# A change to a kernel

A Trainium2 kernel in raw Bass. Each change is traced through the code before it is run; then its result is given, and at the end why.

## The inputs

From the reference program:

~~~python
kernel_name = 'mk_adaln_ffn_d1_seqx_r4_045ed9'
_drawn_inputs = setup_inputs
def setup_inputs(seed: int=0):
    np.random.seed(seed)
    _w = jnp.asarray
    def _rec_inputs():
        import jax
        import jax.numpy as jnp
        _rk = jax.random.key(seed)
        x = -1.394e-06 + 0.9999 * jax.random.normal(jax.random.fold_in(_rk, 1), (64, 64, 512), jnp.float32)
        _lenS = 64 - jax.random.randint(jax.random.fold_in(_rk, 7), (64,), 0, max(1, 64 // 4) + 1, jnp.int32)
        _lenS2 = 64 - jax.random.randint(jax.random.fold_in(_rk, 8), (64,), 0, max(1, 64 // 4) + 1, jnp.int32)
        cond_2048 = -0.00499425 + 1.0058 * jax.random.normal(jax.random.fold_in(_rk, 11), (64, 512), jnp.float32)
        return (x, cond_2048)
    x, cond_2048 = _rec_inputs()
    def _L0_cond_setup():
        import jax, jax.numpy as jnp
        import numpy as np
        B, T, D = (16, 128, 512)
        key = jax.random.key(seed)
        k0, k1, k2, k3 = jax.random.split(key, 4)
        scale = 1.0 / np.sqrt(D)
        return {'initial_state': jax.random.normal(k0, (B, D), jnp.float32), 'inputs': jax.random.normal(k1, (B, T, D), jnp.float32), 'W_ih': jax.random.normal(k2, (D, 3 * D), jnp.float32) * scale, 'W_hh': jax.random.normal(k3, (D, 3 * D), jnp.float32) * scale, 'b_ih': jnp.zeros((3 * D,), jnp.float32), 'b_hh': jnp.zeros((3 * D,), jnp.float32)}
    _L0_cond_all = _L0_cond_setup()
    _L0_cond_in = {k: v for k, v in _L0_cond_all.items() if k in ('W_ih', 'W_hh', 'b_ih', 'b_hh')}
    del _L0_cond_all
    def _L0_ffn_setup():
        import jax, jax.numpy as jnp
        import numpy as np
        EPS = 1e-07
        def per_token_quant_int8(x, eps=EPS):
            absmax = jnp.max(jnp.abs(x), axis=-1, keepdims=True)
            scale = jnp.maximum(absmax, eps) / 127.0
            q = jnp.clip(jnp.round(x / scale), -128, 127).astype(jnp.int8)
            return (q, scale)
        key = jax.random.key(seed)
        k1, k2, k3, k4 = jax.random.split(key, 4)
        B, S, IN, OUT = (4, 1024, 512, 512)
        x = jax.random.normal(k1, (B, S, IN), dtype=jnp.float32)
        weight = jax.random.randint(k2, (OUT, IN), -127, 128, dtype=jnp.int32).astype(jnp.int8)
        w_scale = jax.random.uniform(k3, (OUT, 1), dtype=jnp.float32) * 0.01 + 0.0001
        bias = jax.random.normal(k4, (OUT,), dtype=jnp.float32)
        return {'x': x, 'weight': weight, 'w_scale': w_scale, 'bias': bias}
    _L0_ffn_all = _L0_ffn_setup()
    _L0_ffn_in = {k: v for k, v in _L0_ffn_all.items() if k in ('weight', 'w_scale', 'bias')}
    del _L0_ffn_all
    return {'x': x, 'cond_2048': cond_2048, 'L0_cond_W_ih': _L0_cond_in['W_ih'], 'L0_cond_W_hh': _L0_cond_in['W_hh'], 'L0_cond_b_ih': _L0_cond_in['b_ih'], 'L0_cond_b_hh': _L0_cond_in['b_hh'], 'L0_ffn_weight': _L0_ffn_in['weight'], 'L0_ffn_w_scale': _L0_ffn_in['w_scale'], 'L0_ffn_bias': _L0_ffn_in['bias']}
def setup_inputs(seed=0):
    import zlib
    import numpy as np
    out = dict(_drawn_inputs(seed))
    spreads = {'L0_cond_b_ih': (0.0, 0.1), 'L0_cond_b_hh': (0.0, 0.1)}
    factors = {}
    for name, (base, spread) in spreads.items():
        noise = np.random.default_rng([zlib.crc32(name.encode()), seed]).standard_normal(out[name].shape)
        drawn = base * np.exp(spread * noise) if base else spread * noise
        out[name] = jnp.asarray(drawn.astype(out[name].dtype))
    for name, factor in factors.items():
        out[name] = (out[name] * factor).astype(out[name].dtype)
    return out
~~~

## The kernel

This version passes the check below. Parts that the changes do not touch are left out, as marked.

~~~python
from contextlib import ExitStack
import concourse.bass as bass
from concourse import mybir
def gru_int8_kernel(nc, x_cols, x, h0, W_ih, W_hh_rz, W_hh_n, biases, weight_t, w_scale, ffn_bias, out):
    F32, F32R = mybir.dt.float32, mybir.dt.float32r
    BF16, F16 = mybir.dt.bfloat16, mybir.dt.float16
    I8, I32 = mybir.dt.int8, mybir.dt.int32
    ALU, ACT = mybir.AluOpType, mybir.ActivationFunctionType
    AXIS_X = mybir.AxisListType.X
    B, T, D = x.shape
    P = 128
    K = D // P
    HALF = D // 2
    G = 3 * D
    RZ = 2 * HALF
    PAIRS = T // 2
    BODY = 4
    TRIPS = T // BODY
    FILL = 2
    W_LAST = TRIPS - 3
    PLAIN = 2
    PIECES = [(k, i) for k in range(K) for i in range(3)]
    RING = BODY
    N0 = 2 * RZ
    EPS, QMAX = 1e-7, 127.0
    MAGIC = 1.5 * 2.0 ** 23
    ctx = ExitStack()
    with ctx:
        def sb(name, shape, dt=F32):
            return ctx.enter_context(nc.sbuf_tensor(name, shape, dt))
        def bank(name):
            return ctx.enter_context(nc.psum_tensor(name, [P, 512], F32))
        def sem(name):
            return ctx.enter_context(nc.semaphore(name))
# ... lines 35 to 41 left out
        bias_all = sb("bias_all", [P, 4 * HALF])
# ... lines 43 to 69 left out
        x_raw = sb("x_raw", [P, 2, K, P])
# ... lines 71 to 73 left out
        bias_rows = gi[0:2, 1].rearrange("p t c -> p (t c)")
# ... lines 75 to 96 left out
        tail_ffn16 = sb("tail_ffn16", [P, 2, HALF], F16)
        ps_rz, ps_n, ps_hT = bank("ps_rz"), bank("ps_n"), bank("ps_hT")
        ps_gi = [bank("ps_gi_rz0"), bank("ps_gi_rz1"), bank("ps_gi_n")]
        ps_gi_d, ps_ffn = bank("ps_gi_d"), bank("ps_ffn")
        inv_cols = ps_hT[:, 2 * P:3 * P]
        def gi_bank(p, i):
            if isinstance(p, int) and p == 1 and i < 2:
                return (ps_ffn, ps_gi_d)[i]
            return ps_gi[i]
        gate = ps_n[:, HALF:]
        wih_loaded = [sem(f"wih_loaded{piece}") for piece in range(len(PIECES))]
        whh_rz_loaded = [sem(f"whh_rz_loaded{i}") for i in range(K)]
        whh_n_loaded = [sem(f"whh_n_loaded{j}") for j in range(2)]
        biases_loaded, h0_loaded = sem("biases_loaded"), sem("h0_loaded")
        ffn_consts_loaded, w8_loaded = sem("ffn_consts_loaded"), sem("w8_loaded")
        zeroed, ident_ready = sem("zeroed"), sem("ident_ready")
        warm_ready, x0_lo_ready = sem("warm_ready"), sem("x0_lo_ready")
        ones_ready = sem("ones_ready")
        biases_ready, ffn_w_ready = sem("biases_ready"), sem("ffn_w_ready")
        biases_spread, table_ready = sem("biases_spread"), sem("table_ready")
        wih_hi_ready, wih_lo_ready = sem("wih_hi_ready"), sem("wih_lo_ready")
        x_loaded = [sem("x_loaded0"), sem("x_loaded1")]
        x0_loaded = [sem("x0_loaded0"), sem("x0_loaded1")]
        x0_hi_ready = sem("x0_hi_ready")
        x_hi_ready, x_lo_ready = sem("x_hi_ready"), sem("x_lo_ready")
        gi_done = [sem(f"gi_done{i}") for i in range(3)]
        gi_used = [sem(f"gi_used{i}") for i in range(3)]
        rz_done, n_done = sem("rz_done"), sem("n_done")
        rz_pre_ready, rz_ready = sem("rz_pre_ready"), sem("rz_ready")
        hn_b_ready, r_hn_ready = sem("hn_b_ready"), sem("r_hn_ready")
        n_pre_ready, n_ready = sem("n_pre_ready"), sem("n_ready")
        omz_ready, zh_ready = sem("omz_ready"), sem("zh_ready")
        omz_n_ready, h_ready = sem("omz_n_ready"), sem("h_ready")
        hT_done, hT_ready = sem("hT_done"), sem("hT_ready")
        absmax_ready, absmax_other_ready = sem("absmax_ready"), sem("absmax_other_ready")
# ... lines 132 to 151 left out
        n1_done, n2_done = sem("n1_done"), sem("n2_done")
        p1_sum_ready = sem("p1_sum_ready")
        u2_ready, u2_step_ready = sem("u2_ready"), sem("u2_step_ready")
        u3_ready, v_ready = sem("u3_ready"), sem("v_ready")
        c11_taken, c12_taken, c21_taken, c22_taken = sem("c11_taken"), sem("c12_taken"), sem("c21_taken"), sem("c22_taken")
        n1_taken, n2_taken = sem("n1_taken"), sem("n2_taken")
        x_tok_loaded = [sem("x_tok_loaded0"), sem("x_tok_loaded1")]
        y_stored = [sem("y_stored0"), sem("y_stored1")]
        def wait(eng, semaphore, count):
            if not (isinstance(count, int) and count <= 0):
                eng.wait_ge(semaphore, count)
        LAST = PAIRS - 1
        WARM = 4
        def is_step(t, which):
            return isinstance(t, int) and t == which
        HEADS = [slice(0, B), slice(B, P)]
        def is_wino(trip):
            return not isinstance(trip, int) or trip <= W_LAST
        def after_wino(trip):
            return not isinstance(trip, int) or 0 < trip <= W_LAST + 1
        def has_bias_in_psum(t):
            return isinstance(t, int) and t >= T - 2
        def gi_count(p, i):
            return p + 1 if p < PLAIN else p - (LAST - 1) + PLAIN + (1 if i < 2 else 0)
        def is_pair(p):
            return not isinstance(p, int) or 0 <= p < PAIRS
        def steps(eng, body):
            for trip in range(FILL):
                body(trip)
            with eng.Fori(FILL, TRIPS - 2) as trip:
                body(trip)
            for trip in range(TRIPS - 2, TRIPS):
                body(trip)
        x_steps = x.rearrange("b t d -> t b d")
        out_steps = out.rearrange("b t d -> t b d")
        def finish_y(eng, p, s):
            if is_pair(p):
                eng.wait_ge(acc_scaled_ready, p + 1)
                if isinstance(p, int) and p == 0:
                    eng.wait_ge(ffn_consts_loaded, 32)
                wait(eng, y_ready, p)
                eng.tensor_tensor(ffn16[:], acc_scaled[:], fbias_row[:], ALU.add).then_inc(ffn16_ready, 1)
                eng.wait_ge(ffn16_ready, p + 1)
                eng.wait_ge(x_tok_loaded[s], 16 * (p - s) + 32)
                wait(eng, y_stored[s], 16 * (p - s))
                eng.tensor_tensor(y_tok[:, s], x_tok[:, s], ffn16[:], ALU.add).then_inc(y_ready, 1)
        block = ctx.enter_context(nc.Block())
        @block.sync
        def _(sp):
            def load_x(p, s):
                if is_pair(p):
                    if isinstance(p, int) and p == 2:
                        sp.wait_ge(x0_lo_ready, 2)
                    else:
                        wait(sp, x_hi_ready, p - 2)
                        wait(sp, x_lo_ready, p - 2)
                    sp.dma_start(x_raw[:, s].rearrange("p k n -> p (k n)"),
                                 x_cols[bass.ds(p, 1)].rearrange("a p m -> (a p) m")
                                 ).then_inc(x_loaded[s], 16)
            def load_x_tok(p, s):
                if is_pair(p):
                    wait(sp, y_ready, p - 1)
                    for t2 in range(2):
                        sp.dma_start(x_tok[t2 * B:(t2 + 1) * B, s], x_steps[bass.ds(2 * p + t2, 1)]
                                     ).then_inc(x_tok_loaded[s], 16)
            def store_y(p, s):
                if is_pair(p):
                    sp.wait_ge(y_ready, p + 1)
                    for t2 in range(2):
                        sp.dma_start(out_steps[bass.ds(2 * p + t2, 1)], y_tok[t2 * B:(t2 + 1) * B, s]
                                     ).then_inc(y_stored[s], 16)
            def load_x0(part):
                sp.dma_start(x_raw[:, 0, 2 * part:2 * part + 2].rearrange("p k n -> p (k n)"),
                             x_cols[0, :, 2 * part * P:(2 * part + 2) * P]).then_inc(x0_loaded[part], 16)
            load_x0(0)
            for piece, (k, i) in enumerate(PIECES):
                sp.dma_start(wih[:, i, k], W_ih[i, k]).then_inc(wih_loaded[piece], 16)
                if piece == 1:
                    load_x0(1)
                if piece == 9:
                    load_x(1, 1)
            sp.wait_ge(wih_loaded[7], 16)
            sp.dma_start(h[:, 0], h0[:]).then_inc(h0_loaded, 16)
            for i in range(K):
                sp.dma_start(whh_rz[:, i], W_hh_rz[i]).then_inc(whh_rz_loaded[i], 16)
            for j in range(2):
                sp.dma_start(whh_n[:, 2 * j:2 * j + 2].rearrange("p k n -> p (k n)"), W_hh_n[j]).then_inc(whh_n_loaded[j], 16)
# ... lines 239 to 245 left out
            def body(trip):
                if isinstance(trip, int) and trip == W_LAST + 1:
                    sp.wait_ge(n1_done, W_LAST + 1)
                    for half, rows in enumerate(HEADS):
                        cols = slice(half * HALF, (half + 1) * HALF)
                        sp.dma_start(wscale_half[rows], w_scale[cols].rearrange("n a -> a n").broadcast_to([B, HALF])
                                     ).then_inc(halves_loaded, 16)
                        sp.dma_start(fbias_half[rows], ffn_bias[cols].rearrange("(a n) -> a n", a=1
                                                                                ).broadcast_to([B, HALF])
                                     ).then_inc(halves_loaded, 16)
                        for i in range(2):
                            sp.dma_start(tail_x[rows, i], x_steps[T - 2 + i, :, cols]).then_inc(tail_x_loaded, 16)
                if is_wino(trip):
                    load_x_tok(2 * trip - 1, 1)
                    if isinstance(trip, int) and trip == 0:
                        sp.wait_ge(s_ready, 4)
                    load_x(2 * trip + 4, 0)
# ... lines 263 to 284 left out
        def _(pool):
# ... lines 286 to 289 left out
            def split_x_lo(p, s):
                if is_pair(p):
                    pool.wait_ge(x_hi_ready, p)
                    pool.tensor_tensor(x_lo[:, s], x_raw[:, s], x_hi[:, s].bitcast(F32), ALU.subtract
                                       ).then_inc(x_lo_ready, 1)
            def make_t(i):
                a, b = ((b12, b11), (b22, b11), (b22, b12), (b21, b22))[i]
                pool.tensor_tensor(t_raw[i], a, b, ALU.subtract).then_inc(t_ready, 1)
# ... lines 298 to 306 left out
            def make_s(p, nth):
                pool.wait_ge(x_loaded[0], 8 * p)
                pool.wait_ge(x_loaded[1], 8 * p + 16)
                wait(pool, p3_done, nth)
                a11, a12, a21, a22 = x_raw[:, 0, 0:2], x_raw[:, 0, 2:4], x_raw[:, 1, 0:2], x_raw[:, 1, 2:4]
                pool.tensor_tensor(s_raw[S3], a11, a21, ALU.subtract).then_inc(s_ready, 1)
                pool.tensor_tensor(s_raw[S1], a21, a22, ALU.add).then_inc(s_ready, 1)
                pool.wait_ge(s_ready, 4 * nth + 2)
                pool.tensor_tensor(s_raw[S2], s_raw[S1], a11, ALU.subtract).then_inc(s_ready, 1)
                pool.wait_ge(s_ready, 4 * nth + 3)
                pool.tensor_tensor(s_raw[S4], a12, s_raw[S2], ALU.subtract).then_inc(s_ready, 1)
            def split_s_lo(i, count):
                pool.wait_ge(s_hi_ready, count)
                pool.tensor_tensor(s_lo[:, i], s_raw[i], s_hi[:, i].bitcast(F32), ALU.subtract).then_inc(s_lo_ready, 1)
# ... lines 321 to 342 left out
            def body(trip):
                for s in range(BODY):
                    t = BODY * trip + s
                    pair, ps = 2 * trip + s // 2, s // 2
                    if is_wino(trip) and s == 2:
                        pool.wait_ge(u2_ready, trip + 1)
                        pool.wait_ge(tok_biases_ready, 1)
                        pool.tensor_tensor(u2_step, u2, bias_step, ALU.add).then_inc(u2_step_ready, 1)
                    wait(pool, h_ready, t)
                    pool.wait_ge(rz_ready, t + 1)
                    pool.tensor_tensor(zh[:], rz[:, HALF:RZ], h[:, s % 2], ALU.mult).then_inc(zh_ready, 1)
                    pool.tensor_scalar(omz[:], rz[:, HALF:RZ], -1.0, 1.0, ALU.mult, ALU.add
                                       ).then_inc(omz_ready, 1)
                    if is_wino(trip):
# ... lines 357 to 365 left out
            pool.wait_ge(tail_acc_ready, 1)
            pool.tensor_tensor(tail_scaled[:], tail_acc[:], wscale_half[:], ALU.mult).then_inc(tail_scaled_ready, 1)
            pool.wait_ge(tail_scaled_ready, 1)
            pool.tensor_tensor(tail_ffn16[:, 0], tail_scaled[:], fbias_half[:], ALU.add).then_inc(tail0_ffn16_ready, 1)
            pool.wait_ge(tail0_ffn16_ready, 1)
            pool.tensor_tensor(tail_y[:, 0], tail_x[:, 0], tail_ffn16[:, 0], ALU.add).then_inc(tail0_y_ready, 1)
            pool.wait_ge(last_ffn16_ready, 1)
            pool.wait_ge(x_tok_loaded[0], 16 * (LAST - 1) + 32)
            pool.wait_ge(y_stored[0], 16 * (LAST - 1))
            pool.tensor_tensor(y_tok[:, 0], x_tok[:, 0], ffn16[:], ALU.add).then_inc(last_y_ready, 1)
        @block.scalar
        def _(act):
            act.dma_start(bias_rows, biases[:]).then_inc(biases_loaded, 16)
            act.wait_ge(ones_ready, 1)
            act.activation(inv_wide[:, 0:1], ones[:, 0:1], ACT.Sigmoid).then_inc(table_ready, 1)
            def split_x_hi(p, s, nth=0):
                if is_pair(p):
                    if isinstance(p, int) and p <= PLAIN:
                        wait(act, gi_done[2], p - 1)
                    elif s == 0:
                        act.wait_ge(n1_done, (p - PLAIN) // 2 if isinstance(p, int) else nth)
                    else:
                        act.wait_ge(n2_done, nth + 1)
                    act.wait_ge(x_loaded[s], 8 * (p - s) + 16 * s)
                    act.activation(x_hi[:, s], x_raw[:, s], ACT.Copy).then_inc(x_hi_ready, 1)
            def copy_qT(i, bank_):
                act.wait_ge(tail_qT_done, i + 1)
                act.activation(tail_qT[:, i].rearrange("p j n -> p (j n)"), bank_[:, 0:HALF], ACT.Copy, bias=-MAGIC
                               ).then_inc(tail_qT_ready, 1)
            def copy_hT(t_next, slot):
                act.wait_ge(hT_done, t_next + 1)
                act.activation(hT[:, slot].rearrange("p k b -> p (k b)"), ps_hT[:, 0:2 * P], ACT.Copy
                               ).then_inc(hT_ready, 1)
            for piece, (k, i) in enumerate(PIECES):
                if piece in (0, 2):
                    part = slice(piece, piece + 2)
                    act.wait_ge(x0_loaded[piece // 2], 16)
                    act.activation(x_hi[:, 0, part], x_raw[:, 0, part], ACT.Copy).then_inc(x0_hi_ready, 1)
                act.wait_ge(wih_loaded[piece], 16)
                act.activation(wih_hi[:, k, i * RZ:(i + 1) * RZ], wih[:, i, k], ACT.Copy).then_inc(wih_hi_ready, 1)
                if piece == 9:
                    split_x_hi(1, 1)
            def split_t_hi(i, count):
                act.wait_ge(t_ready, count)
                act.activation(t_hi[:, i], t_raw[i], ACT.Copy).then_inc(t_hi_ready, 1)
            def split_s_hi(nth):
                for i, count in ((S3, 1), (S1, 2), (S2, 3), (S4, 4)):
                    act.wait_ge(s_ready, 4 * nth + count)
                    act.activation(s_hi[:, i], s_raw[i], ACT.Copy).then_inc(s_hi_ready, 1)
            copy_hT(0, 0)
            split_t_hi(T3, 1)
            act.wait_ge(biases_ready, 2)
            for half, tile in enumerate((bias_first, bias_step)):
                for rows in HEADS:
                    act.activation(tile[rows], bias_rzn[HEADS[half], 0:RZ], ACT.Copy).then_inc(tok_biases_copied, 1)
            split_t_hi(T1, 2)
            def body(trip):
                for s in range(BODY):
# ... lines 424 to 429 left out
                    act.wait_ge(rz_pre_ready, t + 1)
                    act.activation(rz[:], ps_rz[:], ACT.Sigmoid).then_inc(rz_ready, 1)
                    if is_step(t, 0):
                        split_x_hi(2, 0)
# ... lines 434 to 464 left out
            steps(act, body)
        @block.vector
        def _(dve):
            dve.memset(warm[:], 1.0).then_inc(warm_ready, 1)
            dve.memset(ones[:], 1.0).then_inc(ones_ready, 1)
            for piece, (k, i) in enumerate(PIECES):
                if piece in (0, 2):
                    part = slice(piece, piece + 2)
                    dve.wait_ge(x0_hi_ready, piece // 2 + 1)
                    dve.tensor_tensor(x_lo[:, 0, part], x_raw[:, 0, part], x_hi[:, 0, part].bitcast(F32), ALU.subtract
                                      ).then_inc(x0_lo_ready, 1)
                if piece == 2:
                    dve.wait_ge(biases_spread, 2)
                    dve.tensor_copy(bias_all[:, 0:RZ], ps_rz[:]).then_inc(biases_ready, 1)
                    dve.tensor_copy(bias_all[:, RZ:], ps_n[:]).then_inc(biases_ready, 1)
                cols = slice(i * RZ, (i + 1) * RZ)
                dve.wait_ge(wih_hi_ready, piece + 1)
                dve.tensor_tensor(wih_lo[:, k, cols], wih[:, i, k], wih_hi[:, k, cols].bitcast(F32), ALU.subtract
                                  ).then_inc(wih_lo_ready, 1)
            dve.wait_ge(biases_ready, 2)
            def take_gi(p, ps, i):
                if not is_pair(p):
                    return
                dve.wait_ge(gi_done[i], gi_count(p, i))
                for t2 in range(2):
                    tok = slice(t2 * B, (t2 + 1) * B)
                    for half in ((i,) if i < 2 else (0, 1)):
                        rows = slice(half * B, (half + 1) * B)
                        cols = slice(0, RZ) if i < 2 else slice(RZ, 3 * HALF)
                        src = gi_bank(p, i)[tok, 0:RZ] if i < 2 else gi_bank(p, i)[tok, half * HALF:(half + 1) * HALF]
                        last = dve.tensor_tensor(gi[rows, ps, t2, cols], src, bias_rzn[rows, cols], ALU.add)
                last.then_inc(gi_used[i], 1)
            def take_n(bank_, ps, done, count, taken):
                dve.wait_ge(done, count)
                for t2 in range(2):
                    for half in range(2):
                        rows = slice(half * B, (half + 1) * B)
                        last = dve.tensor_tensor(gi[rows, ps, t2, RZ:], bank_[t2 * B:(t2 + 1) * B, half * HALF:(half + 1) * HALF],
                                                 bias_rzn[rows, RZ:], ALU.add)
                last.then_inc(taken, 1)
            def take_rz(bank_, addend, half, ps, t2):
                tok, rows = slice(t2 * B, (t2 + 1) * B), slice(half * B, (half + 1) * B)
                return dve.tensor_tensor(gi[rows, ps, t2, 0:RZ], bank_[tok], addend[tok], ALU.add)
            def take_c11(nth):
                dve.wait_ge(p2_done, nth + 1)
                for t2 in range(2):
                    last = take_rz(ps_gi[0], p1_sum, 0, 0, t2)
                last.then_inc(c11_taken, 1)
            def take_c12(nth):
                dve.wait_ge(p3_done, nth + 1)
                dve.wait_ge(v_ready, nth + 1)
                for t2 in range(2):
                    last = take_rz(ps_gi[1], v, 1, 0, t2)
                last.then_inc(c12_taken, 1)
            def take_c21(nth):
                dve.wait_ge(p4_done, nth + 1)
                dve.wait_ge(u3_ready, nth + 1)
                for t2 in range(2):
                    last = take_rz(ps_gi[0], u3, 0, 1, t2)
                last.then_inc(c21_taken, 1)
            def take_c22(nth):
                dve.wait_ge(v_ready, nth + 1)
                for t2 in range(2):
                    last = take_rz(ps_gi_d, v, 1, 1, t2)
                last.then_inc(c22_taken, 1)
            def take_p1(nth):
                dve.wait_ge(p1_done, nth + 1)
                dve.wait_ge(tok_biases_ready, 1)
                dve.tensor_tensor(p1_sum, ps_gi[0][:], bias_first, ALU.add).then_inc(p1_sum_ready, 1)
            def make_u2(nth):
                dve.wait_ge(p6_done, nth + 1)
                dve.wait_ge(p1_sum_ready, nth + 1)
                dve.tensor_tensor(u2, ps_gi[1][:], p1_sum, ALU.add).then_inc(u2_ready, 1)
            def make_u3(nth):
                dve.wait_ge(p7_done, nth + 1)
                dve.wait_ge(u2_step_ready, nth + 1)
                dve.tensor_tensor(u3, ps_gi_d[:], u2, ALU.add).then_inc(u3_ready, 1)
            def make_v(nth):
                dve.wait_ge(p5_done, nth + 1)
                dve.wait_ge(u2_step_ready, nth + 1)
                dve.tensor_tensor(v, ps_gi[2][:], u2_step, ALU.add).then_inc(v_ready, 1)
            def split_t_lo(i, count):
                dve.wait_ge(t_hi_ready, count)
                dve.tensor_tensor(t_lo[:, i], t_raw[i], t_hi[:, i].bitcast(F32), ALU.subtract).then_inc(t_lo_ready, 1)
# ... lines 549 to 578 left out
            def row_max(u, buf, t2, ps):
                if not isinstance(u, int) or u >= 0:
                    own, other = slice(t2 * B, (t2 + 1) * B), slice((1 - t2) * B, (2 - t2) * B)
                    dve.wait_ge(h_ready, u + 1)
                    dve.tensor_reduce(absmax[:], h[:, buf], AXIS_X, ALU.max, apply_absolute_value=True
                                      ).then_inc(absmax_ready, 1)
                    dve.wait_ge(absmax_ready, u + 1)
                    dve.tensor_scalar(absmax_other[own], absmax[other], EPS, None, ALU.max
                                      ).then_inc(absmax_other_ready, 1)
                    dve.wait_ge(absmax_other_ready, u + 1)
                    dve.tensor_scalar(scale[own, ps], absmax[own], absmax_other[own], 1.0 / QMAX, ALU.max, ALU.mult
                                      ).then_inc(scale_ready, 1)
            def invert(p, ps, rows, u, nth):
                if is_pair(p):
                    dve.wait_ge(scale_ready, u + 1)
                    wait(dve, inv_wide_ready, nth)
                    dve.reciprocal(inv[rows], scale[rows, ps]).then_inc(inv_ready, 1)
            def tail_step(i):
                buf = (T - 1 + i) % 2
                dve.wait_ge(h_ready, T - 1 + i)
                dve.tensor_reduce(tail_absmax[:, i], h[:, buf], AXIS_X, ALU.max, apply_absolute_value=True
                                  ).then_inc(tail_absmax_ready, 1)
# ... lines 601 to 637 left out
            def scale_acc(p, ps):
                if is_pair(p):
                    dve.wait_ge(ffn_done, p + 1)
                    if isinstance(p, int) and p == 0:
                        dve.wait_ge(ffn_consts_loaded, 32)
                    wait(dve, ffn16_ready, p)
                    dve.scalar_tensor_tensor(acc_scaled[:], ps_ffn[:], scale[:, ps], wscale_row[:],
                                             ALU.mult, ALU.mult).then_inc(acc_scaled_ready, 1)
            for i in range(3):
                take_gi(0, 0, i)
            def body(trip):
                for s in range(BODY):
# ... lines 650 to 692 left out
                    if has_bias_in_psum(t):
                        dve.wait_ge(rz_ready, t + 1)
                        dve.tensor_tensor(gate, ps_n[:, 0:HALF], rz[:, 0:HALF], ALU.mult).then_inc(r_hn_ready, 1)
                    else:
                        dve.tensor_tensor(gate, ps_n[:, 0:HALF], bias_hn, ALU.add
                                          ).then_inc(hn_b_ready, 1)
                        dve.wait_ge(hn_b_ready, t + 1)
                        dve.wait_ge(rz_ready, t + 1)
                        dve.tensor_tensor(gate, gate, rz[:, 0:HALF], ALU.mult).then_inc(r_hn_ready, 1)
# ... lines 702 to 716 left out
                    dve.wait_ge(zh_ready, t + 1)
                    dve.tensor_tensor(h[:, (s + 1) % 2], gate, zh[:], ALU.add).then_inc(h_ready, 1)
                    if isinstance(t, int) and t == 1:
                        dve.wait_ge(w8_loaded, 16)
# ... lines 721 to 728 left out
            dve.wait_ge(last_acc_ready, 1)
            dve.tensor_tensor(ffn16[:], ps_ffn[:], fbias_row[:], ALU.add).then_inc(last_ffn16_ready, 1)
            dve.wait_ge(halves_loaded, 64)
            dve.wait_ge(tail_ffn_done, 2)
            dve.scalar_tensor_tensor(ps_rz[:, 0:HALF], ps_rz[:, 0:HALF], tail_scale[:, 1], wscale_half[:],
                                     ALU.mult, ALU.mult).then_inc(tail1_acc_ready, 1)
            dve.wait_ge(tail1_acc_ready, 1)
            dve.tensor_tensor(tail_ffn16[:, 1], ps_rz[:, 0:HALF], fbias_half[:], ALU.add).then_inc(tail1_ffn16_ready, 1)
            dve.wait_ge(tail1_ffn16_ready, 1)
            dve.wait_ge(tail_x1_ready, 1)
            dve.tensor_tensor(tail_y[:, 1], ps_gi_d[:, HALF:], tail_ffn16[:, 1], ALU.add).then_inc(tail1_y_ready, 1)
        @block.tensor
        def _(pe):
            PARTS = ((x_hi, wih_hi), (x_lo, wih_hi), (x_hi, wih_lo))
            def gi_matmuls(p, ps, i, k_range):
                if not is_pair(p):
                    return
                if k_range[0] == 0:
                    if p == LAST - 1:
                        pe.wait_ge((c21_taken, c12_taken, n2_taken)[i], W_LAST + 1 + (i == 2))
                    elif gi_bank(p, i) is ps_gi[i]:
                        wait(pe, gi_used[i], gi_count(p, i) - 1)
                    pe.wait_ge(x_lo_ready, p)
                cols = slice(i * RZ, (i + 1) * RZ)
                for k in k_range:
                    for part, (xs, ws) in enumerate(PARTS):
                        last = pe.matmul(gi_bank(p, i)[:], xs[:, ps, k], ws[:, k, cols],
                                         start=(k == 0 and part == 0), stop=(k == K - 1 and part == 2))
                if k_range[-1] == K - 1:
                    last.then_inc(gi_done[i], 1)
            def transpose_h(t_next, buf):
                for j in range(2):
                    last = pe.transpose(ps_hT[:, j * P:(j + 1) * P], h[:, buf, j * P:(j + 1) * P], ident[:])
                last.then_inc(hT_done, 1)
            chunks = [(j, half, 2 * half + j) for j in range(2) for half in range(2)]
            def hn_bias(t_next):
                pe.wait_ge(h_ready, t_next)
                for half in range(2):
                    pe.matmul(ps_n[half * B:(half + 1) * B, 0:HALF], ident[:, half * B:half * B + 1].broadcast_to([P, B]), bias_hn,
                              start=True, stop=False)
            def h_products(slot, first, biased=False):
                for i, (j, kh, k) in enumerate(chunks):
                    if first:
                        pe.wait_ge(whh_rz_loaded[i], 16)
                    for half in range(2):
                        last = pe.matmul(ps_rz[half * B:(half + 1) * B, :], hT[:, slot, 2 * j + kh],
                                         whh_rz[:, i, half * RZ:(half + 1) * RZ], start=(i == 0), stop=(i == K - 1))
                last.then_inc(rz_done, 1)
                for i, (j, kh, k) in enumerate(chunks):
                    if first and i % 2 == 0:
                        pe.wait_ge(whh_n_loaded[i // 2], 16)
                    for half in range(2):
                        last = pe.matmul(ps_n[half * B:(half + 1) * B, 0:HALF], hT[:, slot, 2 * j + kh],
                                         whh_n[:, i, half * HALF:(half + 1) * HALF],
                                         start=(i == 0 and not biased), stop=(i == K - 1))
                last.then_inc(n_done, 1)
            def transpose_inv(p):
                if is_pair(p):
                    pe.wait_ge(inv_wide_ready, p + 1)
                    pe.transpose(inv_cols, inv_wide[:], ident[:]).then_inc(inv_cols_done, 1)
            def ffn_products(p):
                if is_pair(p):
                    pe.wait_ge(q_ready, p + 1)
                    wait(pe, acc_scaled_ready, p)
                    for i, (j, kh, k) in enumerate(chunks):
                        last = pe.matmul(ps_ffn[:], q[:, 2 * j + kh], ffn_w[:, k], start=(i == 0), stop=(i == K - 1))
                    last.then_inc(ffn_done, 1)
            def keep_clock(n):
                for _ in range(n):
                    pe.matmul(ps_gi[0][:], warm[:, 0:P], warm[:], start=True, stop=True)
            def transpose_tail_q(i, bank_):
                pe.wait_ge(tail_rounded_ready, i + 1)
                for j in range(2):
                    last = pe.transpose(bank_[:, j * P:(j + 1) * P], tail_rounded[:, i, j * P:(j + 1) * P], ident[:])
                last.then_inc(tail_qT_done, 1)
            def tail_products(i, bank_):
                pe.wait_ge(tail_qT_ready, i + 1)
                for n, (j, kh, k) in enumerate(chunks):
                    for half in range(2):
                        last = pe.matmul(bank_[half * B:(half + 1) * B, 0:HALF], tail_qT[:, i, j, kh * B:(kh + 1) * B],
                                         ffn_w[:, k, half * HALF:(half + 1) * HALF], start=(n == 0), stop=(n == K - 1))
                last.then_inc(tail_ffn_done, 1)
            def late_fill(t):
# ... lines 812 to 822 left out
                    gi_matmuls(LAST, 1, 0, range(2))
                elif t == T - 4:
                    ffn_products(LAST - 3)
                    gi_matmuls(LAST, 1, 0, range(3, K))
                    gi_matmuls(LAST, 1, 1, range(2))
                elif t == T - 3:
                    transpose_inv(LAST - 2)
                    gi_matmuls(LAST, 1, 1, range(3, K))
                    gi_matmuls(LAST, 1, 2, range(K - 1))
                elif t == T - 2:
                    ffn_products(LAST - 2)
                    pe.wait_ge(gi_used[0], PLAIN + 2)
                    keep_clock(4)
                    transpose_inv(LAST - 1)
                    keep_clock(2)
                else:
                    pe.wait_ge(gi_used[1], PLAIN + 2)
                    transpose_tail_q(0, ps_gi[1])
                    ffn_products(LAST - 1)
                    pe.wait_ge(gi_used[2], PLAIN + 1)
                    tail_products(0, ps_gi[2])
                    keep_clock(4)
            def later_fill(t):
                if t == T - 7:
                    gi_matmuls(LAST - 1, 0, 1, range(1, 2))
                elif t == T - 6:
                    gi_matmuls(LAST - 1, 0, 2, range(1, 2))
                elif t == T - 5:
                    gi_matmuls(LAST, 1, 0, range(2, 3))
                elif t == T - 4:
                    gi_matmuls(LAST, 1, 1, range(2, 3))
                elif t == T - 3:
                    gi_matmuls(LAST, 1, 2, range(K - 1, K))
                else:
                    keep_clock(3)
            def product(bank_, a_hi, a_lo, w_hi, w_lo, first, final):
                for part, (xs, ws) in enumerate(((a_hi, w_hi), (a_lo, w_hi), (a_hi, w_lo))):
                    last = pe.matmul(bank_[:], xs, ws, start=(first and part == 0), stop=(final and part == 2))
                return last
            def by_w(bank_, a, c, k, col, first, final):
                cols = slice(col * RZ, (col + 1) * RZ)
                return product(bank_, x_hi[:, a, c], x_lo[:, a, c], wih_hi[:, k, cols], wih_lo[:, k, cols], first, final)
            def by_t(bank_, a_hi, a_lo, i, c, first, final):
                return product(bank_, a_hi, a_lo, t_hi[:, i, c], t_lo[:, i, c], first, final)
            def p1(trip, c):
                if c == 0:
                    if after_wino(trip):
                        pe.wait_ge(c21_taken, trip)
                    else:
                        pe.wait_ge(gi_used[0], PLAIN)
                    pe.wait_ge(x_lo_ready, 2 * trip + 2)
                last = by_w(ps_gi[0], 0, c, c, 0, c == 0, c == 1)
                if c == 1:
                    last.then_inc(p1_done, 1)
            def p2(trip, c):
                if c == 0:
                    pe.wait_ge(p1_sum_ready, trip + 1)
                last = by_w(ps_gi[0], 0, 2 + c, 2 + c, 0, c == 0, c == 1)
                if c == 1:
                    last.then_inc(p2_done, 1)
            def p6(trip, c):
                if c == 0:
                    if after_wino(trip):
                        pe.wait_ge(c12_taken, trip)
                    else:
                        pe.wait_ge(gi_used[1], PLAIN)
                        pe.wait_ge(t_lo_ready, 2)
                    pe.wait_ge(s_lo_ready, 4 * trip + 2)
                last = by_t(ps_gi[1], s_hi[:, S2, c], s_lo[:, S2, c], T2, c, c == 0, c == 1)
                if c == 1:
                    last.then_inc(p6_done, 1)
            def p7(trip, c):
                if c == 0 and after_wino(trip):
                    pe.wait_ge(c22_taken, trip)
                last = by_t(ps_gi_d, s_hi[:, S3, c], s_lo[:, S3, c], T3, c, c == 0, c == 1)
                if c == 1:
                    last.then_inc(p7_done, 1)
            def p4(trip, c):
                if c == 0:
                    pe.wait_ge(c11_taken, trip + 1)
                    pe.wait_ge(x_lo_ready, 2 * trip + 3)
                    if not after_wino(trip):
                        pe.wait_ge(t_lo_ready, 4)
                last = by_t(ps_gi[0], x_hi[:, 1, 2 + c], x_lo[:, 1, 2 + c], T4, c, c == 0, c == 1)
                if c == 1:
                    last.then_inc(p4_done, 1)
            def p5(trip, c):
                if c == 0:
                    pe.wait_ge(n2_taken, trip + 1)
                    pe.wait_ge(s_lo_ready, 4 * trip + 3)
                    if not after_wino(trip):
                        pe.wait_ge(t_lo_ready, 3)
                last = by_t(ps_gi[2], s_hi[:, S1, c], s_lo[:, S1, c], T1, c, c == 0, c == 1)
                if c == 1:
                    last.then_inc(p5_done, 1)
            def p3(trip, c):
                if c == 0:
                    pe.wait_ge(n1_taken, trip + 1)
                    pe.wait_ge(s_lo_ready, 4 * trip + 4)
                last = product(ps_gi[1], s_hi[:, S4, c], s_lo[:, S4, c], wih_hi[:, 2 + c, RZ:N0], wih_lo[:, 2 + c, RZ:N0],
                               c == 0, c == 1)
                if c == 1:
                    last.then_inc(p3_done, 1)
            def n1(trip, c):
                if c == 0:
                    pe.wait_ge(u2_ready, trip + 1)
                last = by_w(ps_gi[1], 0, c, c, 2, c == 0, c == K - 1)
                if c == K - 1:
                    last.then_inc(n1_done, 1)
            def n2(trip):
                if after_wino(trip):
                    pe.wait_ge(v_ready, trip)
                else:
                    pe.wait_ge(gi_used[2], PLAIN - 1)
                    pe.wait_ge(x_lo_ready, PLAIN - 1)
                for c in range(K):
                    last = by_w(ps_gi[2], 1, c, c, 2, c == 0, c == K - 1)
                last.then_inc(n2_done, 1)
# ... lines 941 to 962 left out
            def wino_rest(trip, s):
                if s == 0:
                    p1(trip, 0)
                elif s == 1:
                    p7(trip, 1)
                elif s == 2:
                    p2(trip, 1)
                else:
                    p4(trip, 1)
            def first_gi(piece, part):
                k, i = PIECES[piece]
                xs, ws = PARTS[part]
                last = pe.matmul(ps_gi[i][:], xs[:, 0, k], ws[:, k, i * RZ:(i + 1) * RZ],
                                 start=(k == 0 and part == 0), stop=(k == K - 1 and part == 2))
                if k == K - 1 and part == 2:
                    last.then_inc(gi_done[i], 1)
            def spread_biases():
                def rows_of(bank_, cols, vec, first, final):
                    for half in range(2):
                        last = pe.matmul(bank_[half * B:(half + 1) * B, cols], ident[0:2, half:half + 1].broadcast_to([2, B]),
                                         vec, start=first, stop=final)
                    return last
                in_rz, in_n = slice(0, RZ), slice(RZ, 3 * HALF)
                hh_rz, hh_n = slice(3 * HALF, 3 * HALF + RZ), slice(3 * HALF + RZ, 6 * HALF)
                pe.wait_ge(ident_ready, 1)
                pe.wait_ge(biases_loaded, 16)
                rows_of(ps_rz, slice(0, RZ), bias_rows[:, in_rz], True, False)
                rows_of(ps_rz, slice(0, RZ), bias_rows[:, hh_rz], False, True).then_inc(biases_spread, 1)
                rows_of(ps_n, slice(0, HALF), bias_rows[:, in_n], True, True)
                rows_of(ps_n, slice(HALF, RZ), bias_rows[:, hh_n], True, True).then_inc(biases_spread, 1)
            pe.wait_ge(warm_ready, 1)
            for _ in range(WARM):
                pe.matmul(ps_ffn[:], warm[:, 0:P], warm[:], start=True, stop=True)
            spread_biases()
            for piece in range(len(PIECES)):
                pe.wait_ge(wih_hi_ready, piece + 1)
                if piece == 6:
                    pe.wait_ge(x0_hi_ready, 2)
                first_gi(piece, 0)
                if piece in (0, 6):
                    pe.wait_ge(x0_lo_ready, piece // 6 + 1)
                first_gi(piece, 1)
                if piece > 0:
                    pe.wait_ge(wih_lo_ready, piece)
                    first_gi(piece - 1, 2)
            pe.wait_ge(wih_lo_ready, len(PIECES))
            first_gi(len(PIECES) - 1, 2)
            pe.wait_ge(ident_ready, 1)
# ... lines 1011 to 1014 left out
            def body(trip):
                for s in range(BODY):
# ... lines 1017 to 1019 left out
                    if is_step(t, 0):
                        pe.wait_ge(biases_ready, 2)
                    h_products(s, is_step(t, 0), has_bias_in_psum(t))
                    if is_wino(trip):
                        wino_fill(trip, s)
# ... lines 1025 to 1027 left out
                    else:
                        late_fill(t)
                    if is_step(t, T - 1):
                        continue
                    pe.wait_ge(h_ready, t + 1)
                    transpose_h(t + 1, (s + 1) % 2)
                    if is_wino(trip):
                        wino_rest(trip, s)
                    elif is_step(t, T - 8):
                        gi_matmuls(LAST - 1, 0, 0, range(1))
                    else:
                        later_fill(t)
                    if isinstance(t, int) and has_bias_in_psum(t + 1):
                        hn_bias(t + 1)
            steps(pe, body)
            keep_clock(12)
            pe.wait_ge(hT_ready, T)
            transpose_tail_q(1, ps_hT)
            keep_clock(3)
            pe.wait_ge(tail_rounded_ready, 2)
            tail_products(1, ps_rz)
def kernel(x, cond_2048, L0_cond_W_ih, L0_cond_W_hh, L0_cond_b_ih, L0_cond_b_hh,
           L0_ffn_weight, L0_ffn_w_scale, L0_ffn_bias):
    import numpy as np
    import concourse.bacc as bacc
    from concourse.bass_utils import run_bass_kernel_spmd
    b, t, d = x.shape
    x_cols = np.ascontiguousarray(
        np.asarray(x).reshape(b, t // 2, 2, d // 128, 128).transpose(1, 4, 3, 2, 0)).reshape(t // 2, 128, -1)
    rows = d // 128
    weight_t = np.ascontiguousarray(np.asarray(L0_ffn_weight).T).view(np.int32)
    weight_t = np.ascontiguousarray(weight_t.reshape(rows, 128, -1).transpose(1, 0, 2)).reshape(128, -1)
    def gate_columns(w):
        g = np.asarray(w).reshape(d, 3, 2, d // 2)
        return [m.reshape(rows, 128, d) for m in (g[:, :2, 0], g[:, :2, 1], g[:, 2])]
    def gate_halves(v):
        return np.asarray(v).reshape(3, 2, d // 2).transpose(1, 0, 2).reshape(2, -1)
    order = [2 * half + j for j in range(2) for half in range(2)]
    hh0, hh1, hhn = [m[order] for m in gate_columns(L0_cond_W_hh)]
    arrays = {
        "x_cols": x_cols, "x": np.asarray(x), "h0": np.ascontiguousarray(np.asarray(cond_2048).reshape(b, 2, d // 2).transpose(1, 0, 2)).reshape(2 * b, -1),
        "W_ih": np.ascontiguousarray(np.stack(gate_columns(L0_cond_W_ih))),
        "W_hh_rz": np.concatenate([hh0, hh1], axis=2),
        "W_hh_n": np.ascontiguousarray(hhn.reshape(2, 2, 128, d).transpose(0, 2, 1, 3)).reshape(2, 128, -1),
        "biases": np.concatenate([gate_halves(L0_cond_b_ih), gate_halves(L0_cond_b_hh)], axis=1),
        "weight_t": weight_t,
        "w_scale": np.asarray(L0_ffn_w_scale), "ffn_bias": np.asarray(L0_ffn_bias),
    }
    nc = bacc.Bacc("TRN2", target_bir_lowering=False, num_devices=1)
    args = [nc.dram_tensor(n, a.shape, mybir.dt.from_np(a.dtype), kind="ExternalInput").ap()
            for n, a in arrays.items()]
    out = nc.dram_tensor("out", x.shape, mybir.dt.float32, kind="ExternalOutput").ap()
# ... lines 1080 to 1083 left out
~~~

## The check

Each version is built for the chip and then run in the instruction-level simulator with its race detector on. The run must end, and the outputs must be finite and agree with the reference within bounds. A version can fail by a data race, a semaphore race, a deadlock, NaN or inf, wrong values, a read of memory that it has not written, or a refusal by the build. The simulator fills memory that was never written with NaN and refuses most reads of bytes that still belong to an earlier tile.

## Change 1, to the kernel above

~~~diff
--- before.py
+++ after.py
@@ -114,6 +114,7 @@
         ones_ready = sem("ones_ready")
         biases_ready, ffn_w_ready = sem("biases_ready"), sem("ffn_w_ready")
         biases_spread, table_ready = sem("biases_spread"), sem("table_ready")
+        bias_rz_summed = sem("bias_rz_summed")
         wih_hi_ready, wih_lo_ready = sem("wih_hi_ready"), sem("wih_lo_ready")
         x_loaded = [sem("x_loaded0"), sem("x_loaded1")]
         x0_loaded = [sem("x0_loaded0"), sem("x0_loaded1")]
@@ -161,7 +162,7 @@
             if not (isinstance(count, int) and count <= 0):
                 eng.wait_ge(semaphore, count)
         LAST = PAIRS - 1
-        WARM = 4
+        WARM = 6
         def is_step(t, which):
             return isinstance(t, int) and t == which
         HEADS = [slice(0, B), slice(B, P)]
@@ -170,7 +171,7 @@
         def after_wino(trip):
             return not isinstance(trip, int) or 0 < trip <= W_LAST + 1
         def has_bias_in_psum(t):
-            return isinstance(t, int) and t >= T - 2
+            return isinstance(t, int) and t == T - 1
         def gi_count(p, i):
             return p + 1 if p < PLAIN else p - (LAST - 1) + PLAIN + (1 if i < 2 else 0)
         def is_pair(p):
@@ -223,7 +224,6 @@
             def load_x0(part):
                 sp.dma_start(x_raw[:, 0, 2 * part:2 * part + 2].rearrange("p k n -> p (k n)"),
                              x_cols[0, :, 2 * part * P:(2 * part + 2) * P]).then_inc(x0_loaded[part], 16)
-            load_x0(0)
             for piece, (k, i) in enumerate(PIECES):
                 sp.dma_start(wih[:, i, k], W_ih[i, k]).then_inc(wih_loaded[piece], 16)
                 if piece == 1:
@@ -375,9 +375,10 @@
             pool.tensor_tensor(y_tok[:, 0], x_tok[:, 0], ffn16[:], ALU.add).then_inc(last_y_ready, 1)
         @block.scalar
         def _(act):
-            act.dma_start(bias_rows, biases[:]).then_inc(biases_loaded, 16)
+            act.dma_start(x_raw[:, 0, 0:2].rearrange("p k n -> p (k n)"), x_cols[0, :, 0:2 * P]).then_inc(x0_loaded[0], 16)
             act.wait_ge(ones_ready, 1)
             act.activation(inv_wide[:, 0:1], ones[:, 0:1], ACT.Sigmoid).then_inc(table_ready, 1)
+            act.dma_start(bias_rows, biases[:]).then_inc(biases_loaded, 16)
             def split_x_hi(p, s, nth=0):
                 if is_pair(p):
                     if isinstance(p, int) and p <= PLAIN:
@@ -474,13 +475,16 @@
                     dve.tensor_tensor(x_lo[:, 0, part], x_raw[:, 0, part], x_hi[:, 0, part].bitcast(F32), ALU.subtract
                                       ).then_inc(x0_lo_ready, 1)
                 if piece == 2:
-                    dve.wait_ge(biases_spread, 2)
-                    dve.tensor_copy(bias_all[:, 0:RZ], ps_rz[:]).then_inc(biases_ready, 1)
-                    dve.tensor_copy(bias_all[:, RZ:], ps_n[:]).then_inc(biases_ready, 1)
+                    dve.wait_ge(biases_loaded, 16)
+                    dve.tensor_tensor(bias_rows[:, 0:RZ], bias_rows[:, 0:RZ], bias_rows[:, 3 * HALF:3 * HALF + RZ], ALU.add
+                                      ).then_inc(bias_rz_summed, 1)
                 cols = slice(i * RZ, (i + 1) * RZ)
                 dve.wait_ge(wih_hi_ready, piece + 1)
                 dve.tensor_tensor(wih_lo[:, k, cols], wih[:, i, k], wih_hi[:, k, cols].bitcast(F32), ALU.subtract
                                   ).then_inc(wih_lo_ready, 1)
+            dve.wait_ge(biases_spread, 2)
+            dve.tensor_copy(bias_all[:, 0:RZ], ps_rz[:]).then_inc(biases_ready, 1)
+            dve.tensor_copy(bias_all[:, RZ:], ps_n[:]).then_inc(biases_ready, 1)
             dve.wait_ge(biases_ready, 2)
             def take_gi(p, ps, i):
                 if not is_pair(p):
@@ -762,7 +766,7 @@
                 last.then_inc(hT_done, 1)
             chunks = [(j, half, 2 * half + j) for j in range(2) for half in range(2)]
             def hn_bias(t_next):
-                pe.wait_ge(h_ready, t_next)
+                pe.wait_ge(hn_b_ready, t_next)
                 for half in range(2):
                     pe.matmul(ps_n[half * B:(half + 1) * B, 0:HALF], ident[:, half * B:half * B + 1].broadcast_to([P, B]), bias_hn,
                               start=True, stop=False)
@@ -832,7 +836,8 @@
                 elif t == T - 2:
                     ffn_products(LAST - 2)
                     pe.wait_ge(gi_used[0], PLAIN + 2)
-                    keep_clock(4)
+                    keep_clock(2)
+                    hn_bias(T - 1)
                     transpose_inv(LAST - 1)
                     keep_clock(2)
                 else:
@@ -977,24 +982,23 @@
                 if k == K - 1 and part == 2:
                     last.then_inc(gi_done[i], 1)
             def spread_biases():
-                def rows_of(bank_, cols, vec, first, final):
+                def rows_of(bank_, cols, vec):
                     for half in range(2):
                         last = pe.matmul(bank_[half * B:(half + 1) * B, cols], ident[0:2, half:half + 1].broadcast_to([2, B]),
-                                         vec, start=first, stop=final)
+                                         vec, start=True, stop=True)
                     return last
-                in_rz, in_n = slice(0, RZ), slice(RZ, 3 * HALF)
-                hh_rz, hh_n = slice(3 * HALF, 3 * HALF + RZ), slice(3 * HALF + RZ, 6 * HALF)
                 pe.wait_ge(ident_ready, 1)
                 pe.wait_ge(biases_loaded, 16)
-                rows_of(ps_rz, slice(0, RZ), bias_rows[:, in_rz], True, False)
-                rows_of(ps_rz, slice(0, RZ), bias_rows[:, hh_rz], False, True).then_inc(biases_spread, 1)
-                rows_of(ps_n, slice(0, HALF), bias_rows[:, in_n], True, True)
-                rows_of(ps_n, slice(HALF, RZ), bias_rows[:, hh_n], True, True).then_inc(biases_spread, 1)
+                rows_of(ps_n, slice(0, HALF), bias_rows[:, RZ:3 * HALF])
+                rows_of(ps_n, slice(HALF, RZ), bias_rows[:, 3 * HALF + RZ:]).then_inc(biases_spread, 1)
+                pe.wait_ge(bias_rz_summed, 1)
+                rows_of(ps_rz, slice(0, RZ), bias_rows[:, 0:RZ]).then_inc(biases_spread, 1)
             pe.wait_ge(warm_ready, 1)
             for _ in range(WARM):
                 pe.matmul(ps_ffn[:], warm[:, 0:P], warm[:], start=True, stop=True)
-            spread_biases()
             for piece in range(len(PIECES)):
+                if piece == 2:
+                    spread_biases()
                 pe.wait_ge(wih_hi_ready, piece + 1)
                 if piece == 6:
                     pe.wait_ge(x0_hi_ready, 2)
@@ -1037,8 +1041,6 @@
                         gi_matmuls(LAST - 1, 0, 0, range(1))
                     else:
                         later_fill(t)
-                    if isinstance(t, int) and has_bias_in_psum(t + 1):
-                        hn_bias(t + 1)
             steps(pe, body)
             keep_clock(12)
             pe.wait_ge(hT_ready, T)
~~~

### Trace

1. The diff in order:
   - New semaphore `bias_rz_summed`.
   - `WARM` goes from 4 to 6 (matmuls into `ps_ffn`).
   - `has_bias_in_psum` is now true only for t == T-1.
   - SP loses `load_x0(0)`. ACT issues that load into `x_raw[:, 0, 0:2]` and then, after its Sigmoid, the `bias_rows` load.
   - DVE at piece 2 sums two ranges of `bias_rows` in place. The copies to `bias_all` move behind the piece loop.
   - `hn_bias` waits on `hn_b_ready` instead of `h_ready`.
   - `late_fill(T-2)` gains `hn_bias(T - 1)`, with `keep_clock(4)` cut to 2.
   - `spread_biases` runs at piece 2 with single matmuls per output.
   - The `hn_bias(t + 1)` call after `transpose_h` is removed.

2. Sizes: B=64, T=64, D=512, HALF=256, RZ=512, PAIRS=32, LAST=31. The two extra warm matmuls overwrite `ps_ffn` on PE, each with `start=True`. No printed reader uses that bank before a real group starts in it. This closes.

3. Does moving the x0 load lose an order? The bytes and `x0_loaded[0]` are unchanged, with one increment of 16. ACT waits `x0_loaded[0] >= 16` before `x_hi`, and DVE reads after `x0_hi_ready`. The next writer of slot 0, `load_x(2, 0)`, waits `x0_lo_ready, 2`, which follows both reads. The transfer is a plain copy, and the Trainium skill's DMA page lets ACT issue one through HWDGE. No stale read remains.

4. Is the bias sum in range? `bias_rows` is `gi[0:2, 1]` flattened, 2 x 768 = 1536 columns. DVE writes 0:512 from 0:512 plus 768:1280, both inputs starting at partition 0. PE may meanwhile read `RZ:3 * HALF` = 512:768 and `3 * HALF + RZ:` = 1280:1536, disjoint from the write. PE reads 0:512 only after `pe.wait_ge(bias_rz_summed, 1)`. The DMA fill precedes all of this through `biases_loaded >= 16` on both engines. Output widths are 256, 256 and 512, matching the vectors.

5. Can the start form a cycle? PE at piece 2 needs the DVE sum. DVE reaches that after `x0_hi_ready >= 2` and `wih_hi_ready >= 2`, both from ACT. ACT at pieces 0 to 2 needs only DMA completions and `ones_ready`, which DVE posts as its second instruction. At piece 9, `split_x_hi(1, 1)` has `wait(act, gi_done[2], 0)`, which emits nothing. The chain ends without returning to PE.

6. Are the moved `bias_all` copies still protected? They wait `biases_spread, 2`, the sum of the `ps_n` and `ps_rz` increments, and 2 needs both. PE first writes `ps_rz` and `ps_n` again in `h_products` at t=0, behind `pe.wait_ge(biases_ready, 2)`. ACT's bias copies wait for the same value. `take_gi(0, ...)` follows DVE's own wait on 2. `gi` slot 1, which holds `bias_rows`, is overwritten later on DVE, after it has seen `biases_spread` 2, hence after the PE reads. The second `ps_n` matmul's `start=True` clears bits and not data, and nothing accumulates there, so the values survive. The summed bias replaces two accumulated matmuls and is equal up to rounding.

7. Counts of `hn_b_ready`: the DVE else branch increments it for t = 0, 1, ..., 62, reaching 1, 2, ..., 63. At t=63 the biased branch has no increment. At t=62 DVE's own wait is `t + 1` = 63, and PE's new wait is `hn_bias(63)`: `hn_b_ready >= 63`. The count is met by DVE after `n_done` of step 62, which PE's `h_products` has already issued. Parts of `late_fill`, `wino_fill` and the vector body are not printed; nothing printed makes DVE's add at t=62 depend on PE work queued behind `hn_bias`.

8. Is the accumulation at t=63 right? `hn_bias(63)` writes `ps_n[:, 0:HALF]` for both row halves with `start=True`. Then `h_products(..., biased=True)` at t=63 uses `start=False` on the n group, adding to the bias. Between them PE issues `transpose_inv`, `keep_clock(2)`, `transpose_h`, `keep_clock(3)` and the rz products, all in other banks. At t=62 the group is unbiased and DVE adds `bias_hn`. Arithmetic is consistent for both steps.

9. Does PE's earlier write overlap a live access of `ps_n`? The wait value 63 comes from
   `dve.tensor_tensor(gate, ps_n[:, 0:HALF], bias_hn, ALU.add).then_inc(hn_b_ready, 1)`.
   So columns 0:256 have been read when PE proceeds, and at byte level the write is safe. But `gate = ps_n[:, HALF:]` is columns 256:512 of the same 2 KiB bank, on the same 128 partitions. After that increment DVE still runs `dve.tensor_tensor(gate, gate, rz[:, 0:HALF], ALU.mult)`, and finally `dve.tensor_tensor(h[:, (s + 1) % 2], gate, zh[:], ALU.add)`, which posts `h_ready` 63. All these touch bank `ps_n`.

10. Does anything order those against the two bias matmuls? PE before `hn_bias(63)` waits only `gi_used[0] >= PLAIN + 2` and `hn_b_ready >= 63`; the `h_ready >= 63` wait now comes after `late_fill`. In the other direction, DVE's multiply waits `hn_b_ready` and `rz_ready` 63, and the final add waits `zh_ready` 63, none of which follows the bias matmuls. The same add that releases PE releases the multiply. The old call came after `pe.wait_ge(h_ready, t + 1)`, with the last `gate` read complete; that order is gone. Per the Trainium skill's PSUM page, a TensorE write and a VectorE read or write in one bank and quadrant at once is a collision even at disjoint columns, and hardware does not arbitrate it. The bias matmuls cover all four quadrants, as does `gate`.

11. Could a printed earlier wait hide it? `gi_used[0] >= 4` comes from a `take_gi` of the last pair, whose place in the DVE body is not printed. Even if it came late in step 62 it would not cover the final `gate` read, unless it followed that add; the printed code does not show this. The pair's rz share belongs to LAST and is produced from t=59 on, so an early release is plausible.

12. Weighing: the start-up rework closes at every point, counts and values agree, and no deadlock is visible. The one open fault is the unordered PE write into bank `ps_n` beside DVE's work in `gate` at t=62. The expected failure is a PSUM bank conflict. A pass remains possible if only byte overlap is judged, or if the unprinted placement of `take_gi` orders the two.

Verdict before the run: it fails with a data race (chance of passing: 34 in 100).

### Result

The version failed with a data race.

~~~text
PsumBankConflict: PSUM bank conflict (core 0): DVE READ(ps_n) and the earlier PE WRITE(ps_n) both use PSUM bank 1, partitions 0-31, and nothing orders them: the earlier instruction is PE instruction #2367 and engine DVE is only synchronized with PE instructions through #2360.
Prior Instruction I-2626 :  PE Matmult wait:S[hn_b_ready]>=63 out=[dt.float32@ps_n_set:[[512, 64], [1, 256]]] in=[dt.float32@bias_all_set+768:[[1024, 128], [1, 256]], dt.float32@ident_set:[[128, 128], [0, 64]]] start_tensor_calc=True stop_tensor_calc=False tile_size=(128, 64) tile_position=(0, 0) 
Current Instruction I-1611 : DVE TensorTensor wait:S[rz_ready]>=63 out=[dt.float32@ps_n_set+256:[[512, 128], [1, 256]]] in=[dt.float32@ps_n_set+256:[[512, 128], [1, 256]], dt.float32@rz_set:[[512, 128], [1, 256]]] op=AluOpType.mult  update:S[r_hn_ready]++1
~~~

## Trying a fix

Step 10 found this: PE instruction #2367, released by `hn_b_ready` 63, writes `ps_n` unordered with DVE's `gate` multiply in bank 1. The repair here puts `hn_bias(T - 1)` behind `h_ready` 63, without holding up `transpose_inv`.

~~~diff
--- before.py
+++ after.py
@@ -767,5 +767,5 @@
             chunks = [(j, half, 2 * half + j) for j in range(2) for half in range(2)]
             def hn_bias(t_next):
-                pe.wait_ge(hn_b_ready, t_next)
+                pe.wait_ge(h_ready, t_next)
                 for half in range(2):
                     pe.matmul(ps_n[half * B:(half + 1) * B, 0:HALF], ident[:, half * B:half * B + 1].broadcast_to([P, B]), bias_hn,
@@ -838,5 +838,4 @@
                     pe.wait_ge(gi_used[0], PLAIN + 2)
                     keep_clock(2)
-                    hn_bias(T - 1)
                     transpose_inv(LAST - 1)
                     keep_clock(2)
@@ -1042,4 +1041,6 @@
                     else:
                         later_fill(t)
+                    if isinstance(t, int) and has_bias_in_psum(t + 1):
+                        hn_bias(t + 1)
             steps(pe, body)
             keep_clock(12)
~~~

The add that posts `h_ready` 63 is the last use of `gate` at t=62, so the bias matmuls now follow all work in that bank. They precede `h_products` at t=63 in PE's queue, so accumulation still starts from the bias. PE already waits for that count before `transpose_h`, so no new cycle arises. The remaining risk is a later fault in unprinted tail lines that the stop hid; the start-up rework closes in the trace. Chance of passing: 92 in 100.

The patched version passed the check.

The run confirms that the bank pair is now ordered and that values and counts agree in the simulator; it was not run on a chip. The patch cures the fault. It gives up issuing the bias matmuls in `late_fill`, and keeps the start-up rework and the single biased step. Directly before `transpose_h` would also follow the `h_ready` wait. That `gate` has no use after the add rests partly on left-out lines.

## Why change 1 failed

The deciding rule is in the Trainium skill's PSUM page: a TensorE write and a VectorE access to one bank and quadrant must be ordered, disjoint columns included. The page reports wrong reads and a hardware error when they overlap in time, so results on a chip can be wrong; this version was not run there. Before the change, the `h_ready` wait protected these lines, because DVE posts it after its last printed `gate` read.

The trace in hindsight. Steps 9 and 10 decided it, and they hold on the point that matters. The counts hold too: 63 increments for t = 0 to 62, and `gi_used[0]` at `PLAIN + 2` = 4. One statement is inexact: step 10 says that PE waits only on `gi_used[0]` and `hn_b_ready` before `hn_bias(63)`, but `ffn_products(LAST - 2)` just before also waits on `q_ready` 30 and `acc_scaled_ready` 29. The message shows that these waits do not order the pair either. Step 11 rested on an unprinted `take_gi` placement, and its doubt is settled: nothing ordered the pair. Step 12's doubt about byte overlap is settled too, since the checker judges banks. Steps 2 to 6 cleared the start-up; the patched version keeps it unchanged and passes, which supports them in the simulator. The failing run got past the wait that step 7 counts, and the patched version keeps the bias and product groups of step 8 but issues the bias matmuls later.

To carry over. When a PE write into PSUM is moved earlier by waiting on a semaphore that marks one column range as read, check every access by another engine to the other columns of that bank in the quadrants that the write touches: each must be ordered either before the write or after it.
